# A change to a kernel

A Trainium2 kernel in raw Bass. Each change is traced through the code before it is run; then its result is given, and at the end why.

## The inputs

From the reference program:

~~~python
kernel_name = 'mk_vit_tower_d1_tok_img1024_r4_e381e9'
~~~

The reference program's inputs, by name, type and shape:

~~~text
x: float32 [64, 3, 96, 96]
L0_tok_W: float32 [256, 768]
L0_tok_b: float32 [256]
L0_tok_cls_token: float32 [1, 1, 256]
L0_tok_pos_embedding: float32 [1, 37, 256]
L0_attn_Wq: float32 [256, 1024]
L0_attn_bq: float32 [1024]
L0_attn_Wk: float32 [256, 1024]
L0_attn_bk: float32 [1024]
L0_attn_Wv: float32 [256, 1024]
L0_attn_bv: float32 [1024]
L0_attn_Wo: float32 [1024, 256]
L0_attn_bo: float32 [256]
L0_ffn_q_node_w: float32 [15, 256]
L0_ffn_q_node_b: float32 [15]
L0_ffn_q_w1: float32 [16, 256, 64]
L0_ffn_q_b1: float32 [16, 64]
L0_ffn_q_w2: float32 [16, 64, 256]
L0_ffn_q_b2: float32 [16, 256]
L0_ffn_k_node_w: float32 [15, 256]
L0_ffn_k_node_b: float32 [15]
L0_ffn_k_w1: float32 [16, 256, 64]
L0_ffn_k_b1: float32 [16, 64]
L0_ffn_k_w2: float32 [16, 64, 256]
L0_ffn_k_b2: float32 [16, 256]
L0_ffn_v_node_w: float32 [15, 256]
L0_ffn_v_node_b: float32 [15]
L0_ffn_v_w1: float32 [16, 256, 64]
L0_ffn_v_b1: float32 [16, 64]
L0_ffn_v_w2: float32 [16, 64, 256]
L0_ffn_v_b2: float32 [16, 256]
~~~

## The kernel

This version passes the check below. Parts that the changes do not touch are left out, as marked.

~~~python
import concourse.bass as bass
from concourse import mybir
from contextlib import ExitStack
import numpy as np
IMAGES, CHANNELS, SIDE, PATCH, D = 64, 3, 96, 16, 256
PATCHES = (SIDE // PATCH) ** 2
PER_TILE = 3
ROWS = PER_TILE * (PATCHES + 1) + 1
TILES = -(-IMAGES // PER_TILE)
GT = 4
GROUPS = -(-TILES // GT)
TAIL = TILES - GT * (GROUPS - 1)
W = GT * ROWS
KX = CHANNELS * PATCH * PATCH // 128
KD = D // 128
HEADS, HD = 16, 64
PAIRS = HEADS // 2
INNER = HEADS * HD
TREES, LEAVES, NODES, LEAF_W, DEPTH = 3, 16, 15, 64, 4
HID = LEAVES * LEAF_W
CH = HID // 128
BIG = 2.0 ** 126
EPS = 1e-5
OFF_ROW = 0
ONE_ROW = 48
SEL_ROWS = (0, 64)
XHI, XLO = 0, GT * KX * ROWS
WT = 2 * GT * KX * ROWS
WQ = WT + 2 * KX * D
WSIZE = 2 * KD * INNER
WK, WV, WO = WQ + WSIZE, WQ + 2 * WSIZE, WQ + 3 * WSIZE
ARENA = WO + WSIZE
W1 = [0, WQ, WV]
W2 = [WSIZE, WK, WO]
STAGE = 1024
NODE_W = -1
PIECES, _at = [], 0
_HALVES = [(w, WSIZE // 2, half * STAGE, STAGE) for half in range(2) for w in (WV, WQ, WK, WO)]
_TREES = [(w, WSIZE // 2, half * STAGE, STAGE) for t in range(TREES) for w in (W1[t], W2[t]) for half in range(2)]
for _dst, _size, _off, _n in [(WT, KX * D, 0, STAGE), (WT, KX * D, STAGE, KX * D - STAGE), *_HALVES,
                              (NODE_W, KD * 128, 0, KD * 128), *_TREES]:
    PIECES.append((_at, _n, _dst, _size, _off))
    _at += _n
WT_PIECES = 2
HALF_PIECES = 4
P1_PIECES = WT_PIECES + 2 * HALF_PIECES + 1
SLOTS = 4
CONSTS = 4
CONSTS2 = 5
def first_group(g):
    return isinstance(g, int) and g == 0
def build_program(nc, x, weights, pos, tok, ident, mask, mask_bias, bv, bo, cols, e_mask, b1, b2, steer, out):
    f32, f32r, bf16 = mybir.dt.float32, mybir.dt.float32r, mybir.dt.bfloat16
    ALU, ACT, AX = mybir.AluOpType, mybir.ActivationFunctionType, mybir.AxisListType
    R = ROWS
    HW = GT * R // 2
    with ExitStack() as ctx:
        def sb(name, shape, dt=f32):
            return ctx.enter_context(nc.sbuf_tensor("sb_" + name, shape, dt))
        def sem(name):
            return ctx.enter_context(nc.semaphore(name))
        arena = sb("arena", [128, ARENA], f32r)
        node_w = sb("node_w", [128, 2, KD, 128], f32r)
        xT = sb("xT", [128, 2, KD, W], f32r)
        pairT = sb("pairT", [128, 3, 2, W], f32r)
        e_sb = sb("e_sb", [128, TREES, HID], bf16)
        b2_sb = sb("b2_sb", [128, TREES, D], f32r)
        routeT = sb("routeT", [128, W], bf16)
        selT = sb("selT", [128, W], f32r)
        bitsT = sb("bitsT", [128, W], bf16)
        steer_sb = sb("steer_sb", [128, 256], bf16)
        x_raw = sb("x_raw", [128, GT, KX * R])
        stage = sb("stage", [128, 2, STAGE])
        h_all = sb("h_all", [128, TILES, D])
        xn = sb("xn", [R, GT, D])
        q_pad = sb("q_pad", [128, 2, GT, 2, R])
        k_sb = sb("k_sb", [128, 2, W])
        v_sb = sb("v_sb", [128, 2, GT, D])
        s_sb = sb("s_sb", [R, 2, GT, 2 * R])
        bv_sb = sb("bv_sb", [R, INNER])
        bo_sb = sb("bo_sb", [R, D])
        pos_sb = sb("pos_sb", [R, D])
        mask_sb = sb("mask_sb", [R, R])
        maskb_sb = sb("maskb_sb", [R, R])
        id_sb = sb("id_sb", [128, 128])
        cols_sb = sb("cols_sb", [128, 2 * PAIRS + 3])
        stats = sb("stats", [R, GT, 6])
        mv = sb("mv", [R, GT, 2])
        bearer = sb("bearer", [R, 2])
        std = sb("std", [R, GT])
        rstd = sb("rstd", [R, GT])
        mean2 = sb("mean2", [R, TILES])
        var2 = sb("var2", [R, TILES])
        std2 = sb("std2", [R, TILES])
        rstd2 = sb("rstd2", [R, TILES])
        neg_max = sb("neg_max", [R, GT])
        row_sum = sb("row_sum", [R, GT])
        row_inv = sb("row_inv", [R, GT])
        h_stage = h_all[:, 3 * GT:5 * GT, :].rearrange("p t n -> p (t n)")
        qT = q_pad[:, :, :, :, :].rearrange("p a t b r -> p (a t b r)").rearrange("p (z k w) -> p z k w", z=2, k=KD)
        soft_in = s_sb[:, 0, 0:2, :].rearrange("p a b -> p (a b)")
        probs = s_sb[:, 0, 2:4, :].rearrange("p a b -> p (a b)")
        probsT = s_sb[:, 1, 0:2, :].rearrange("p a b -> p (a b)")
        v2 = v_sb[0:R, 0, :, :]
        out_sb = v_sb[0:R, 1, :, :]
        banks = [ctx.enter_context(nc.psum_tensor(f"bank{i}", [128, 512], f32)) for i in range(8)]
        ring = banks[0:2]
        wo_acc = banks[2:4]
        s_ps = banks[4:6]
        o_ps = banks[6:8]
        hid_ps = banks[2:5]
        down = banks[5:7]
        side = banks[7]
        consts = sem("consts")
        consts2 = sem("consts2")
        pos_ready = sem("pos_ready")
        bias_in = sem("bias_in")
        bias_step = sem("bias_step")
        bias_rows = sem("bias_rows")
        prelude = sem("prelude")
        x_loaded = [sem("x_loaded0"), sem("x_loaded1")]
        staged = [sem(f"staged{i}") for i in range(SLOTS)]
        staged2 = [sem(f"staged2_{i}") for i in range(2)]
        piece_hi = sem("piece_hi")
        piece_lo = sem("piece_lo")
        x_hi = sem("x_hi")
        x_lo = sem("x_lo")
        tok_done = sem("tok_done")
        h_ready = sem("h_ready")
        stat_step = sem("stat_step")
        var_ready = sem("var_ready")
        std_ready = sem("std_ready")
        xn_ready = sem("xn_ready")
        bo_added = sem("bo_added")
        centred = sem("centred")
        t_done = sem("t_done")
        xT_hi = sem("xT_hi")
        xT_lo = sem("xT_lo")
        v_done = sem("v_done")
        v_ready = sem("v_ready")
        q_done = sem("q_done")
        q_ready = sem("q_ready")
        k_done = sem("k_done")
        k_ready = sem("k_ready")
        s_done = sem("s_done")
        s_ready = sem("s_ready")
        o_done = sem("o_done")
        o_hi = sem("o_hi")
        o_lo = sem("o_lo")
        wo_done = sem("wo_done")
        h2_ready = sem("h2_ready")
# ... lines 152 to 173 left out
        def part(base, size, low):
            return arena[:, base + low * size:base + (low + 1) * size]
        def tok_w(k, low):
            return part(WT, KX * D, low)[:, k * D:(k + 1) * D]
        def in_w(base, k, c, n, low):
            at = c // 512 * STAGE + k * 512 + c % 512
            return part(base, KD * INNER, low)[:, at:at + n]
        def out_w(base, c, m, n, low):
            return part(base, CH * D, low)[:, c * D + m:c * D + m + n]
        def piece_dst(i, low):
            _, n, dst, size, off = PIECES[i]
            if dst == NODE_W:
                return node_w[:, low, :, :].rearrange("p k n -> p (k n)")
            return part(dst, size, low)[:, off:off + n]
        def slot(i):
            n = PIECES[i][1]
            if i >= P1_PIECES:
                at, turn = (i - P1_PIECES) % 2, (i - P1_PIECES) // 2 + 1
                return stage[:, at, 0:n], staged2[at], 16 * turn
            at = i % SLOTS
            return ([stage[:, at, 0:n]] if at < 2 else
                    [h_stage[:, (at - 2) * STAGE:(at - 2) * STAGE + n]])[0], staged[at], 16 * (i // SLOTS + 1)
        PRODUCTS = [(0, 0), (0, 1), (1, 0)]
        def tiles_of(g, lo, n):
            return bass.ds(g * GT + lo, n)
        def bank_of(nt, pair):
            return pair if nt == GT else 1
        def for_groups(eng, body):
            body(0, GT, GT)
            with eng.Fori(1, GROUPS - 2) as g:
                body(g, GT, GT)
            body(GROUPS - 2, GT, TAIL)
            body(GROUPS - 1, TAIL, 0)
        block = ctx.enter_context(nc.Block())
        @block.sync
        def _(sp):
            def load_x(g, half):
                sp.dma_start(x_raw[:, 2 * half:2 * half + 2, :],
                             x[tiles_of(g, 2 * half, 2), :, :].rearrange("t p n -> p t n")).then_inc(x_loaded[half], 16)
            def load_piece(i):
                at, n, _, _, _ = PIECES[i]
                dst, arrived, _ = slot(i)
                if i >= SLOTS:
                    sp.wait_ge(piece_lo, i + 1 - SLOTS if i < P1_PIECES else max(P1_PIECES, i - 1))
                sp.dma_start(dst, weights[:, at:at + n]).then_inc(arrived, 16)
            load_piece(0)
            load_x(0, 0)
            load_piece(1)
            load_x(0, 1)
            for i in range(WT_PIECES, SLOTS):
                load_piece(i)
            for dst, src in ((pos_sb, pos), (xn[:, 0, :], tok), (id_sb, ident), (cols_sb, cols)):
                sp.dma_start(dst[:, :], src[:, :]).then_inc(consts, 16)
            for i in range(SLOTS, P1_PIECES):
                load_piece(i)
                if i == SLOTS:
                    for dst, src in ((bo_sb, bo), (bv_sb, bv), (mask_sb, mask), (maskb_sb, mask_bias), (steer_sb, steer)):
                        sp.dma_start(dst[:, :], src[:, :]).then_inc(consts2, 16)
            with sp.Fori(1, GROUPS - 1) as g:
                sp.wait_ge(x_lo, 2 * g)
                load_x(g, 0)
                load_x(g, 1)
            sp.wait_ge(x_lo, 2 * (GROUPS - 1))
            load_x(GROUPS - 1, 0)
            sp.wait_ge(bias_rows, 16 * 3 * TREES)
            for i in range(P1_PIECES, len(PIECES)):
                load_piece(i)
            def store(g, nt):
                sp.wait_ge(out_ready, 2 * g + nt // 2)
                sp.dma_start(out[tiles_of(g, 0, nt), :, :].rearrange("t p n -> p t n"),
                             out_sb[:, 0:nt, :]).then_inc(stored, 16)
            with sp.Fori(0, GROUPS - 1) as g:
                store(g, GT)
            store(GROUPS - 1, TAIL)
            sp.wait_ge(stored, 16 * GROUPS)
        @block.gpsimd
        def _(pool):
            nc.gpsimd.memset(q_pad[:, :, :, :, :], 0.0).then_inc(prelude, 1)
            def split_biases():
                b1_raw = stage[0:TREES, 0, :]
                b2_raw = stage[:, 1, 0:TREES * D]
                b1_parts = [stage[0:TREES, 1, 0:HID // 2].bitcast(bf16), stage[0:TREES, 1, HID // 2:HID].bitcast(bf16)]
                pool.wait_ge(piece_lo, P1_PIECES)
                pool.dma_start(b1_raw, b1[:, :]).then_inc(bias_in, 16)
                pool.dma_start(b2_raw, b2[:, :]).then_inc(bias_in, 16)
                pool.dma_start(e_sb[:, :, :].rearrange("p t n -> p (t n)"), e_mask[:, :]).then_inc(bias_in, 16)
                pool.wait_ge(bias_in, 48)
                b2_all = b2_sb[:, :, :].rearrange("p t n -> p (t n)")
                low = slice(SEL_ROWS[1], 128)
                nc.gpsimd.tensor_copy(b2_all, b2_raw).then_inc(bias_step, 1)
                pool.wait_ge(bias_step, 1)
                nc.gpsimd.tensor_tensor(b2_all[low, :], b2_raw[low, :], b2_all[low, :].bitcast(f32),
                                        ALU.subtract).then_inc(bias_step, 1)
                pool.wait_ge(bias_step, 2)
                for i in range(3):
                    piece = b1_parts[i % 2]
                    if i == 2:
                        pool.wait_ge(bias_rows, 32 * TREES)
                    nc.gpsimd.tensor_copy(piece, b1_raw).then_inc(bias_step, 1)
                    pool.wait_ge(bias_step, 2 * i + 3)
                    for t in range(TREES):
                        pool.dma_start(e_sb[ONE_ROW + i:ONE_ROW + i + 1, t, :], piece[t:t + 1, :]).then_inc(bias_rows, 16)
                    if i < 2:
                        nc.gpsimd.tensor_tensor(b1_raw, b1_raw, piece, ALU.subtract).then_inc(bias_step, 1)
                        pool.wait_ge(bias_step, 2 * i + 4)
            pool.wait_ge(consts2, 16 * CONSTS2)
            def add_bo(g, nt):
                pool.wait_ge(xn_ready, g + 1)
                h = h_all[0:R, tiles_of(g, 0, nt), :]
                nc.gpsimd.tensor_tensor(h, h, bo_sb[:, :].unsqueeze(1).to_broadcast([R, nt, D]), ALU.add).then_inc(bo_added, 1)
            def x_split_lo(g, half):
                pool.wait_ge(x_hi, 2 * g + half + 1)
                n = 2 * KX * R
                nc.gpsimd.tensor_tensor(arena[:, XLO + half * n:XLO + (half + 1) * n],
                                        x_raw[:, 2 * half:2 * half + 2, :].rearrange("p t n -> p (t n)"),
                                        arena[:, XHI + half * n:XHI + (half + 1) * n].bitcast(f32),
                                        ALU.subtract).then_inc(x_lo, 1)
            add_bo(0, GT)
            x_split_lo(1, 0)
# ... lines 293 to 301 left out
            def split_piece(i):
                src, arrived, value = slot(i)
                pool.wait_ge(arrived, value)
                nc.gpsimd.tensor_copy(piece_dst(i, 0), src).then_inc(piece_hi, 1)
                pool.wait_ge(piece_hi, i + 1)
                nc.gpsimd.tensor_tensor(piece_dst(i, 1), src, piece_dst(i, 0).bitcast(f32), ALU.subtract).then_inc(piece_lo, 1)
            def normalise(g, nt):
                pool.wait_ge(rstd2_ready, g + 1)
                pool.wait_ge(t_done, KD * (GROUPS + g))
                cut = tiles_of(g, 0, nt)
                nc.gpsimd.tensor_tensor(xn[:, 0:nt, :], h_all[0:R, cut, :], mean2[:, cut].unsqueeze(2).to_broadcast([R, nt, D]),
                                        ALU.subtract).then_inc(centred, 1)
                pool.wait_ge(centred, g + 1)
                nc.gpsimd.tensor_tensor(xn[:, 0:nt, :], xn[:, 0:nt, :], rstd2[:, cut].unsqueeze(2).to_broadcast([R, nt, D]),
                                        ALU.mult).then_inc(xn_ready, 1)
            normalise(0, GT)
            per = 2
            at = P1_PIECES
            pool.wait_ge(tok_done, 2 * (GROUPS - 1) + TAIL // 2)
            for i in range(at, at + 2 * per):
                split_piece(i)
            pool.wait_ge(q_done, PAIRS * GROUPS)
            pool.wait_ge(k_done, PAIRS * GROUPS)
            for i in range(at + 2 * per, at + 5 * per):
                split_piece(i)
# ... lines 327 to 333 left out
        def _(act):
            def split_hi(i):
                src, arrived, value = slot(i)
                act.wait_ge(arrived, value)
                nc.scalar.activation(piece_dst(i, 0), src, ACT.Copy).then_inc(piece_hi, 1)
            def x_split_hi(g, half):
                act.wait_ge(x_loaded[half], 16 * (g + 1))
                if not first_group(g):
                    act.wait_ge(tok_done, 2 * g)
                n = 2 * KX * R
                nc.scalar.activation(arena[:, XHI + half * n:XHI + (half + 1) * n],
                                     x_raw[:, 2 * half:2 * half + 2, :].rearrange("p t n -> p (t n)"),
                                     ACT.Copy).then_inc(x_hi, 1)
            def root(g, nt):
                act.wait_ge(var_ready, g + 1)
                nc.scalar.activation(std[:, 0:nt], mv[:, 0:nt, 1], ACT.Sqrt).then_inc(std_ready, 1)
            def transposed_hi(n, nt):
                for k in range(KD):
                    act.wait_ge(t_done, KD * n + k + 1)
                    nc.scalar.activation(xT[:, 0, k, 0:nt * R], ring[k][:, 0:nt * R], ACT.Copy).then_inc(xT_hi, 1)
            def q_evac(g, nt, j):
                act.wait_ge(q_done, PAIRS * g + j + 1)
                if j >= 2:
                    act.wait_ge(s_done, 2 * PAIRS * g + nt // 2 * (j - 1))
                for half in range(2):
                    rows = slice(HD * half, HD * (half + 1))
                    last = nc.scalar.activation(q_pad[rows, j % 2, 0:nt, half, :],
                                                ring[0][rows, 0:nt * R].rearrange("p (t r) -> p t r", r=R),
                                                ACT.Identity, bias=cols_sb[rows, j:j + 1])
                last.then_inc(q_ready, 1)
            def o_evac_hi(g, nt, j):
                if j >= 2:
                    act.wait_ge(wo_done, PAIRS * g + j - 1)
                for tp in range(nt // 2):
                    act.wait_ge(o_done, 2 * PAIRS * g + nt // 2 * j + tp + 1)
                    for half in range(2):
                        rows = slice(HD * half, HD * (half + 1))
                        src = o_ps[tp][rows, 0:2 * HW].rearrange("p (t h r) -> p t h r", t=2, h=2)
                        last = nc.scalar.activation(
                            pairT[rows, j % 2, 0, tp * HW:(tp + 1) * HW].rearrange("p (t r) -> p t r", r=R),
                            src[:, :, half, :], ACT.Copy)
                    last.then_inc(o_hi, 1)
# ... lines 376 to 378 left out
            for i in range(2, 6):
                split_hi(i)
            root(0, GT)
            transposed_hi(0, GT)
            for i in range(6, P1_PIECES):
                split_hi(i)
            def attention(g, nt, nxt):
                for j in range(PAIRS + 3):
                    if j < PAIRS:
                        q_evac(g, nt, j)
                    if j in (1, 2) and 2 * (j - 1) < nxt:
                        x_split_hi(g + 1, j - 1)
                    if j == 3 and not first_group(g):
                        root2(g - 1, GT)
                    if j == 6 and nxt:
                        root(g + 1, nxt)
                    if j == 8:
                        transposed_hi(g + 1, nxt or GT)
                    if 2 <= j < PAIRS + 2:
                        o_evac_hi(g, nt, j - 2)
            def root2(g, nt):
                act.wait_ge(var2_ready, g + 1)
                nc.scalar.activation(std2[:, tiles_of(g, 0, nt)], var2[:, tiles_of(g, 0, nt)], ACT.Sqrt).then_inc(std2_ready, 1)
            for_groups(act, attention)
            root2(GROUPS - 1, TAIL)
            def hidden_hi(g, nt, s):
                act.wait_ge(up_done, 3 * CH * g + s + 1)
                if s >= 3:
                    act.wait_ge(down_done, 3 * CH * g + s - 2)
                nc.scalar.activation(pairT[:, s % 3, 0, 0:nt * R], hid_ps[s % 3][:, 0:nt * R], ACT.Relu).then_inc(hid_hi, 1)
            def probs_out(g, nt):
                act.wait_ge(pt_done, g + 1)
                nc.scalar.activation(probsT[:, 0:nt * R], ring[1][0:R, 0:nt * R], ACT.Copy).then_inc(pt_ready, 1)
            def ffn(g, nt, nxt, first=False):
                for s in range(TREES * CH + 2):
                    if s < TREES * CH:
                        hidden_hi(g, nt, s)
                    for tree in range(2):
                        if s == CH * (tree + 1) + 1:
                            act.wait_ge(down_done, 3 * CH * g + CH * (tree + 1))
                            for m in range(KD):
                                last = nc.scalar.activation(qT[:, tree, m, 0:nt * R], down[m][:, 0:nt * R], ACT.Copy)
# ... lines 421 to 427 left out
            def exps(g, nt):
                act.wait_ge(max_ready, g + 1)
                for t in range(nt):
                    last = nc.scalar.activation(probs[:, t * R:(t + 1) * R], soft_in[:, t * R:(t + 1) * R], ACT.Exp,
                                                bias=neg_max[:, t:t + 1], accum_out=row_sum[:, t:t + 1])
                last.then_inc(exp_ready, 1)
# ... lines 434 to 441 left out
        def _(dve):
            def split_lo(i):
                src, _, _ = slot(i)
                dve.wait_ge(piece_hi, i + 1)
                nc.vector.tensor_tensor(piece_dst(i, 1), src, piece_dst(i, 0).bitcast(f32),
                                        ALU.subtract).then_inc(piece_lo, 1)
            def x_split_lo(g, half):
                dve.wait_ge(x_hi, 2 * g + half + 1)
                n = 2 * KX * R
                nc.vector.tensor_tensor(arena[:, XLO + half * n:XLO + (half + 1) * n],
                                        x_raw[:, 2 * half:2 * half + 2, :].rearrange("p t n -> p (t n)"),
                                        arena[:, XHI + half * n:XHI + (half + 1) * n].bitcast(f32),
                                        ALU.subtract).then_inc(x_lo, 1)
            def embed(g, nt):
                for tp in range(nt // 2):
                    dve.wait_ge(tok_done, 2 * g + tp + 1)
                    nc.vector.tensor_tensor(h_all[0:R, tiles_of(g, 2 * tp, 2), :],
                                            ring[bank_of(nt, tp)][0:R, :].rearrange("p (t n) -> p t n", t=2),
                                            pos_sb[:, :].unsqueeze(1).to_broadcast([R, 2, D]), ALU.add).then_inc(h_ready, 1)
            def moments(g, nt):
                base = 0 if first_group(g) else 5 * g - 2
# ... lines 463 to 472 left out
                dve.wait_ge(stat_step, base + 2)
                nc.vector.tensor_scalar(mv[:, 0:nt, 1], mv[:, 0:nt, 1], EPS, None, ALU.add).then_inc(var_ready, 1)
            def normalise(g, nt):
                dve.wait_ge(std_ready, g + 1)
                nc.vector.reciprocal(rstd[:, 0:nt], std[:, 0:nt]).then_inc(stat_step, 1)
                dve.wait_ge(stat_step, 3 if first_group(g) else 5 * g + 1)
                if not first_group(g):
                    dve.wait_ge(t_done, KD * g)
                for t in range(nt):
                    last = nc.vector.tensor_scalar(xn[:, t, :], h_all[0:R, tiles_of(g, t, 1), :].rearrange("p t n -> p (t n)"),
                                                   mv[:, t, 0:1], rstd[:, t:t + 1], ALU.subtract, ALU.mult)
                last.then_inc(xn_ready, 1)
            def transposed_lo(n, nt):
                for k in range(KD):
                    dve.wait_ge(xT_hi, KD * n + k + 1)
                    nc.vector.tensor_tensor(xT[:, 1, k, 0:nt * R], ring[k][:, 0:nt * R],
                                            xT[:, 0, k, 0:nt * R].bitcast(f32), ALU.subtract).then_inc(xT_lo, 1)
            def v_evac(g, nt, quarter):
                if quarter >= 2:
                    dve.wait_ge(o_done, 2 * PAIRS * g + nt // 2 * (2 * quarter - 2))
                for tp in range(nt // 2):
                    dve.wait_ge(v_done, PAIRS * g + nt // 2 * quarter + tp + 1)
                    nc.vector.tensor_tensor(v_sb[0:R, quarter % 2, 2 * tp:2 * tp + 2, :],
                                            ring[bank_of(nt, tp)][0:R, :].rearrange("p (t n) -> p t n", t=2),
                                            bv_sb[:, quarter * D:(quarter + 1) * D].unsqueeze(1).to_broadcast([R, 2, D]),
                                            ALU.add).then_inc(v_ready, 1)
            def k_evac(g, nt, j):
                dve.wait_ge(k_done, PAIRS * g + j + 1)
                if j >= 2:
                    dve.wait_ge(s_done, 2 * PAIRS * g + nt // 2 * (j - 1))
                nc.vector.tensor_scalar(k_sb[:, j % 2, 0:nt * R], ring[1][:, 0:nt * R], cols_sb[:, PAIRS + j:PAIRS + j + 1],
                                        None, ALU.add).then_inc(k_ready, 1)
            def s_evac(g, nt, j):
                if j >= 2:
                    dve.wait_ge(o_done, 2 * PAIRS * g + nt // 2 * (j - 1))
                for tp in range(nt // 2):
                    dve.wait_ge(s_done, 2 * PAIRS * g + nt // 2 * j + tp + 1)
                    nc.vector.tensor_tensor(s_sb[:, j % 2, 2 * tp:2 * tp + 2, :].rearrange("p t (h r) -> p (t h) r", h=2),
                                            s_ps[tp][0:R, 0:2 * HW].rearrange("p (b r) -> p b r", r=R),
                                            mask_sb[:, :].unsqueeze(1).to_broadcast([R, 4, R]), ALU.mult).then_inc(s_ready, 1)
            def o_evac_lo(g, nt, j):
                for tp in range(nt // 2):
                    dve.wait_ge(o_hi, 2 * PAIRS * g + nt // 2 * j + tp + 1)
                    for half in range(2):
                        rows = slice(HD * half, HD * (half + 1))
                        src = o_ps[tp][rows, 0:2 * HW].rearrange("p (t h r) -> p t h r", t=2, h=2)
                        cut = slice(tp * HW, (tp + 1) * HW)
                        last = nc.vector.tensor_tensor(
                            pairT[rows, j % 2, 1, cut].rearrange("p (t r) -> p t r", r=R), src[:, :, half, :],
                            pairT[rows, j % 2, 0, cut].bitcast(f32).rearrange("p (t r) -> p t r", r=R), ALU.subtract)
                    last.then_inc(o_lo, 1)
            def residual(g, nt):
                dve.wait_ge(wo_done, PAIRS * (g + 1))
                dve.wait_ge(bo_added, g + 1)
                for tp in range(nt // 2):
                    h = h_all[0:R, tiles_of(g, 2 * tp, 2), :]
                    nc.vector.tensor_tensor(h, wo_acc[tp][0:R, :].rearrange("p (t n) -> p t n", t=2), h, ALU.add).then_inc(h2_ready, 1)
            def moments2(g, nt):
                dve.wait_ge(h2_ready, 2 * g + nt // 2)
# ... lines 532 to 542 left out
                nc.vector.tensor_copy(mean2[:, tiles_of(g, 0, nt)], mv[:, 0:nt, 0])
                nc.vector.tensor_scalar(var2[:, tiles_of(g, 0, nt)], mv[:, 0:nt, 1], EPS, None, ALU.add).then_inc(var2_ready, 1)
            def invert2(g, nt):
                dve.wait_ge(std2_ready, g + 1)
                nc.vector.reciprocal(rstd2[:, tiles_of(g, 0, nt)], std2[:, tiles_of(g, 0, nt)]).then_inc(rstd2_ready, 1)
# ... lines 548 to 552 left out
            dve.wait_ge(consts, 16 * CONSTS)
            nc.vector.tensor_tensor(pos_sb[:, :], pos_sb[:, :], xn[:, 0, :], ALU.add).then_inc(pos_ready, 1)
            dve.wait_ge(pos_ready, 1)
            embed(0, GT)
            moments(0, GT)
            for i in (4, 5):
                split_lo(i)
            normalise(0, GT)
            transposed_lo(0, GT)
            for i in range(6, P1_PIECES):
                split_lo(i)
            dve.wait_ge(consts2, 16 * CONSTS2)
            def attention(g, nt, nxt):
                for j in range(PAIRS + 3):
                    if j < PAIRS:
                        if j % 2 == 0:
                            v_evac(g, nt, j // 2)
                        if j == 5 and nxt:
                            embed(g + 1, nxt)
                        k_evac(g, nt, j)
                    if j == 0 and not first_group(g):
                        residual(g - 1, GT)
                    if j == 2 and not first_group(g):
                        moments2(g - 1, GT)
                    if j == 4 and not first_group(g):
                        invert2(g - 1, GT)
                    if j == 8:
                        transposed_lo(g + 1, nxt or GT)
                    if 1 <= j < PAIRS + 1:
                        s_evac(g, nt, j - 1)
                    if 2 <= j < PAIRS + 2:
                        o_evac_lo(g, nt, j - 2)
                    if j == 5 and nxt:
                        moments(g + 1, nxt)
                    if j == 6 and nxt:
                        normalise(g + 1, nxt)
# ... lines 589 to 592 left out
            def route_bits(g, nt):
                dve.wait_ge(score_done, g + 1)
                nc.vector.tensor_scalar(bitsT[:, 0:nt * R], side[:, 0:nt * R], cols_sb[:, 2 * PAIRS:2 * PAIRS + 1], 0.0,
                                        ALU.add, ALU.is_ge).then_inc(bits_ready, 1)
            def route(g, nt):
                for n, (dst, src) in enumerate(((routeT, ring[1]), (selT, side))):
                    dve.wait_ge(count_done, 2 * g + n + 1)
                    nc.vector.tensor_scalar(dst[:, 0:nt * R], src[:, 0:nt * R], cols_sb[:, 2 * PAIRS + 1 + n:2 * PAIRS + 2 + n],
                                            None, ALU.is_ge).then_inc(route_ready, 1)
            def hidden_lo(g, nt, s):
                dve.wait_ge(hid_hi, 3 * CH * g + s + 1)
                nc.vector.scalar_tensor_tensor(pairT[:, s % 3, 1, 0:nt * R], hid_ps[s % 3][:, 0:nt * R], 0.0,
                                               pairT[:, s % 3, 0, 0:nt * R].bitcast(f32), ALU.max, ALU.subtract).then_inc(hid_lo, 1)
            def softmax_in(g, nt):
                dve.wait_ge(att_done, g + 1)
                nc.vector.scalar_tensor_tensor(soft_in[:, 0:nt * R].rearrange("p (t r) -> p t r", r=R),
                                               ring[0][0:R, 0:nt * R].rearrange("p (t r) -> p t r", r=R), float(D) ** -0.5,
                                               maskb_sb[:, :].unsqueeze(1).to_broadcast([R, nt, R]),
                                               ALU.mult, ALU.add).then_inc(soft_step, 1)
                dve.wait_ge(soft_step, 3 * g + 1)
                nc.vector.tensor_reduce(row_inv[:, 0:nt], soft_in[:, 0:nt * R].rearrange("p (t r) -> p t r", r=R),
                                        AX.X, ALU.max).then_inc(soft_step, 1)
                dve.wait_ge(soft_step, 3 * g + 2)
                nc.vector.tensor_scalar(neg_max[:, 0:nt], row_inv[:, 0:nt], -1.0, None, ALU.mult).then_inc(max_ready, 1)
# ... lines 617 to 657 left out
        def _(pe):
            def embed(g, nt):
                for t in range(nt):
                    if t % 2 == 0:
                        pe.wait_ge(x_lo, 2 * g + t // 2 + 1)
                    for k in range(KX):
                        for n, (a, b) in enumerate(PRODUCTS):
                            at = (XLO if a else XHI) + t * KX * R + k * R
                            last = nc.tensor.matmul(ring[bank_of(nt, t // 2)][0:R, t % 2 * D:(t % 2 + 1) * D], arena[:, at:at + R],
                                                    tok_w(k, b), start=(k == n == 0), stop=(k == KX - 1 and n == 2),
                                                    skip_group_check=True)
                    if t % 2:
                        last.then_inc(tok_done, 1)
            def turn(n, nt):
                pe.wait_ge(xn_ready, n + 1)
                for k in range(KD):
                    for t in range(nt):
                        last = nc.tensor.transpose(ring[k][:, t * R:(t + 1) * R], xn[:, t, k * 128:(k + 1) * 128],
                                                   id_sb[0:R, 0:R])
                    last.then_inc(t_done, 1)
            def values(g, nt, quarter):
                if quarter == 0:
                    pe.wait_ge(xT_lo, KD * (g + 1))
                for t in range(nt):
                    bank = bank_of(nt, t // 2)
                    if t % 2 == 0 and quarter:
                        pe.wait_ge(k_ready if bank else q_ready, PAIRS * g + 2 * quarter)
                    n = 0
                    for k in range(KD):
# ... lines 687 to 693 left out
            def project(g, nt, j, bank, base, done):
                n = 0
                for k in range(KD):
                    for a, b in PRODUCTS:
                        last = nc.tensor.matmul(ring[bank][:, 0:nt * R], in_w(base, k, 128 * j, 128, a),
                                                xT[:, b, k, 0:nt * R], start=(n == 0), stop=(n == 5))
                        n += 1
                last.then_inc(done, 1)
            def scores(g, nt, j):
                pe.wait_ge(q_ready, PAIRS * g + j + 1)
                pe.wait_ge(k_ready, PAIRS * g + j + 1)
                for t in range(nt):
                    if t % 2 == 0:
                        if j:
                            pe.wait_ge(s_ready, 2 * PAIRS * g + nt // 2 * (j - 1) + t // 2 + 1)
                    last = nc.tensor.matmul(s_ps[t // 2][0:R, t % 2 * 2 * R:(t % 2 + 1) * 2 * R],
                                            k_sb[:, j % 2, t * R:(t + 1) * R],
                                            q_pad[:, j % 2, t, :, :].rearrange("p h r -> p (h r)"),
                                            start=True, stop=True, skip_group_check=True)
                    if t % 2:
                        last.then_inc(s_done, 1)
            def mix(g, nt, j):
                pe.wait_ge(v_ready, PAIRS * g + nt // 2 * (j // 2 + 1))
                for t in range(nt):
                    if t % 2 == 0:
                        pe.wait_ge(s_ready, 2 * PAIRS * g + nt // 2 * j + t // 2 + 1)
                        if j:
                            pe.wait_ge(o_lo, 2 * PAIRS * g + nt // 2 * (j - 1) + t // 2 + 1)
                    last = nc.tensor.matmul(o_ps[t // 2][:, t % 2 * 2 * R:(t % 2 + 1) * 2 * R],
                                            v_sb[0:R, j // 2 % 2, t, j % 2 * 128:(j % 2 + 1) * 128],
                                            s_sb[:, j % 2, t, :], start=True, stop=True, skip_group_check=True)
                    if t % 2:
                        last.then_inc(o_done, 1)
            def project_out(g, nt, j):
                pe.wait_ge(o_lo, 2 * PAIRS * g + nt // 2 * (j + 1))
                if j == 0 and not first_group(g):
                    pe.wait_ge(h2_ready, 2 * g)
                for t in range(nt):
                    for n, (a, b) in enumerate(PRODUCTS):
                        last = nc.tensor.matmul(wo_acc[t // 2][0:R, t % 2 * D:(t % 2 + 1) * D],
                                                pairT[:, j % 2, a, t * R:(t + 1) * R], out_w(WO, j, 0, D, b),
                                                start=(j == 0 and n == 0 and t % 2 == 0),
                                                stop=(j == PAIRS - 1 and n == 2), skip_group_check=True)
                last.then_inc(wo_done, 1)
            def node_scores(g, nt):
                pe.wait_ge(xT_lo, KD * (GROUPS + g + 1))
                n = 0
                for k in range(KD):
                    for a, b in PRODUCTS:
                        last = nc.tensor.matmul(side[:, 0:nt * R], node_w[:, a, k, :], xT[:, b, k, 0:nt * R],
                                                start=(n == 0), stop=(n == 5))
                        n += 1
                last.then_inc(score_done, 1)
            def path_counts(g, nt):
                pe.wait_ge(bits_ready, g + 1)
                nc.tensor.matmul(ring[1][:, 0:nt * R], steer_sb[:, 0:128], bitsT[:, 0:nt * R],
                                 start=True, stop=True).then_inc(count_done, 1)
                nc.tensor.matmul(side[:, 0:nt * R], steer_sb[:, 128:256], bitsT[:, 0:nt * R],
                                 start=True, stop=True).then_inc(count_done, 1)
            pe.wait_ge(piece_lo, WT_PIECES)
            embed(0, GT)
            pe.wait_ge(consts, 16 * CONSTS)
            turn(0, GT)
            pe.wait_ge(prelude, 1)
            def attention(g, nt, nxt):
                for j in range(PAIRS + 3):
                    if first_group(g) and j in (0, PAIRS // 2):
                        pe.wait_ge(piece_lo, WT_PIECES + (HALF_PIECES if j else 0) + 3)
                    if first_group(g) and j in (3, 3 + PAIRS // 2):
                        pe.wait_ge(piece_lo, WT_PIECES + (HALF_PIECES if j > 3 else 0) + 4)
                    if j < PAIRS:
                        if j % 2 == 0:
                            values(g, nt, j // 2)
                        if j == 5 and nxt:
                            pe.wait_ge(q_ready, PAIRS * g + j)
                            pe.wait_ge(k_ready, PAIRS * g + j)
                            embed(g + 1, nxt)
                        if j % 2 == 0 and nt == GT:
                            pe.wait_ge(v_ready, PAIRS * g + j + 1)
                        elif j == 5 and nxt == GT:
                            pe.wait_ge(h_ready, 2 * (g + 1) + 1)
                        elif j:
                            pe.wait_ge(q_ready, PAIRS * g + j)
                        project(g, nt, j, 0, WQ, q_done)
                        if j % 2 == 0:
                            pe.wait_ge(v_ready, PAIRS * g + nt // 2 * (j // 2 + 1))
                        elif j == 5 and nxt:
                            pe.wait_ge(h_ready, 2 * (g + 1) + nxt // 2)
                        else:
                            pe.wait_ge(k_ready, PAIRS * g + j)
                        project(g, nt, j, 1, WK, k_done)
                    if j == 8:
                        pe.wait_ge(q_ready, PAIRS * (g + 1))
                        pe.wait_ge(k_ready, PAIRS * (g + 1))
                        turn(g + 1, nxt or GT)
                    if 1 <= j < PAIRS + 1:
                        scores(g, nt, j - 1)
                    if 2 <= j < PAIRS + 2:
                        mix(g, nt, j - 2)
                    if j >= 3:
                        project_out(g, nt, j - 3)
# ... lines 795 to 838 left out
            def attend(g, nt):
                pe.wait_ge(down_q, 2 * (g + 1))
                for t in range(nt):
                    for k in range(KD):
                        last = nc.tensor.matmul(ring[0][0:R, t * R:(t + 1) * R], qT[:, 0, k, t * R:(t + 1) * R],
                                                qT[:, 1, k, t * R:(t + 1) * R], start=(k == 0), stop=(k == KD - 1),
                                                skip_group_check=True)
                last.then_inc(att_done, 1)
            def turn_probs(g, nt):
                pe.wait_ge(exp_ready, g + 1)
                for t in range(nt):
                    last = nc.tensor.transpose(ring[1][0:R, t * R:(t + 1) * R], probs[:, t * R:(t + 1) * R], id_sb[0:R, 0:R])
                last.then_inc(pt_done, 1)
            def weigh(g, nt):
                pe.wait_ge(pt_ready, g + 1)
                pe.wait_ge(down_v, g + 1)
                for t in range(nt):
                    last = nc.tensor.matmul(ring[t // 2][0:R, t % 2 * D:(t % 2 + 1) * D], probsT[:, t * R:(t + 1) * R],
                                            v2[:, t, :], start=True, stop=True, skip_group_check=True)
                    if t % 2:
                        last.then_inc(av_done, 1)
# ... lines 860 to 896 left out
def launch_arrays(i):
# ... lines 898 to 905 left out
    def chunks(w):
        return w.reshape(-1, 128, w.shape[1]).transpose(1, 0, 2).reshape(128, -1)
    def by_halves(w):
        return w.reshape(KD, 128, 2, 512).transpose(1, 2, 0, 3).reshape(128, -1)
    def padded(w, rows):
        return np.concatenate([w, np.zeros((rows - w.shape[0],) + w.shape[1:], w.dtype)])
# ... lines 912 to 925 left out
    pos[0, :patch_rows] = np.tile(p[1:], (PER_TILE, 1))
# ... lines 927 to 957 left out
    return dict(
        x=xt.reshape(TILES, 128, -1), weights=weights, pos=pos[0], tok=pos[1], ident=np.eye(128, dtype=f),
        mask=np.where(same, f(HD ** -0.5), f(0)), mask_bias=np.where(same, f(0), f(-1e30)),
        bv=np.tile(i["L0_attn_bv"], (ROWS, 1)), bo=np.tile(i["L0_attn_bo"], (ROWS, 1)), cols=cols.astype(f),
        e_mask=e_mask.reshape(128, -1).astype(bf), b1=np.stack([i[f"L0_ffn_{c}_b1"].reshape(-1) for c in trees]),
        b2=b2.reshape(128, -1), steer=steer.reshape(128, -1).astype(bf))
def kernel(**inputs):
# ... lines 965 to 968 left out
    args = {k: nc.dram_tensor(k, a.shape, mybir.dt.from_np(a.dtype), kind="ExternalInput").ap() for k, a in arrays.items()}
    out = nc.dram_tensor("out", (TILES, ROWS, D), mybir.dt.float32, kind="ExternalOutput").ap()
# ... lines 971 to 976 left out
~~~

## The check

Each version is built for the chip and then run in the instruction-level simulator with its race detector on. The run must end, and the outputs must be finite and agree with the reference within bounds. A version can fail by a data race, a semaphore race, a deadlock, NaN or inf, wrong values, a read of memory that it has not written, or a refusal by the build. The simulator fills memory that was never written with NaN and refuses most reads of bytes that still belong to an earlier tile. The race detector takes semaphore waits and drains, with what follows from them, as order. Queue order serves between TensorE's matmuls and transposes, except in the row-tile case below; on another engine it does not order a compute instruction's write after an earlier compute instruction's read, whatever the distance. It also counts as data races, when nothing orders them, two engines on one PSUM bank and 32-partition quadrant, reads included; two matmuls from different row tiles of one tiling mode into one bank and quadrant; and two Pool instructions in which different Q7 cores both read or both write the same 16 partitions, the cores being counted from each operand's start partition. A wait on an engine's compute instruction covers its earlier compute instructions. Most reads of SBUF or PSUM bytes last written under another tensor's name are refused, padding included.

## Change 1, to the kernel above

~~~diff
--- before.py
+++ after.py
@@ -45,6 +45,7 @@
 HALF_PIECES = 4
 P1_PIECES = WT_PIECES + 2 * HALF_PIECES + 1
 SLOTS = 4
+EARLY = P1_PIECES + 4
 CONSTS = 4
 CONSTS2 = 5
 def first_group(g):
@@ -70,13 +71,13 @@
         bitsT = sb("bitsT", [128, W], bf16)
         steer_sb = sb("steer_sb", [128, 256], bf16)
         x_raw = sb("x_raw", [128, GT, KX * R])
-        stage = sb("stage", [128, 2, STAGE])
+        x_flat = x_raw[:, :, :].rearrange("p t n -> p (t n)")
         h_all = sb("h_all", [128, TILES, D])
         xn = sb("xn", [R, GT, D])
-        q_pad = sb("q_pad", [128, 2, GT, 2, R])
-        k_sb = sb("k_sb", [128, 2, W])
+        q_pad = sb("q_pad", [128, 2, 2, GT, 2, R], f32r)
+        k_high = sb("k_high", [128, 2, W], f32r)
         v_sb = sb("v_sb", [128, 2, GT, D])
-        s_sb = sb("s_sb", [R, 2, GT, 2 * R])
+        s_sb = sb("s_sb", [128, 2, GT, 2 * R])
         bv_sb = sb("bv_sb", [R, INNER])
         bo_sb = sb("bo_sb", [R, D])
         pos_sb = sb("pos_sb", [R, D])
@@ -97,10 +98,13 @@
         row_sum = sb("row_sum", [R, GT])
         row_inv = sb("row_inv", [R, GT])
         h_stage = h_all[:, 3 * GT:5 * GT, :].rearrange("p t n -> p (t n)")
-        qT = q_pad[:, :, :, :, :].rearrange("p a t b r -> p (a t b r)").rearrange("p (z k w) -> p z k w", z=2, k=KD)
-        soft_in = s_sb[:, 0, 0:2, :].rearrange("p a b -> p (a b)")
-        probs = s_sb[:, 0, 2:4, :].rearrange("p a b -> p (a b)")
-        probsT = s_sb[:, 1, 0:2, :].rearrange("p a b -> p (a b)")
+        k_low = pairT[:, 2, :, :]
+        v_stage = v_sb[:, :, :, :].rearrange("p a t n -> p a (t n)")
+        s_stage = s_sb[:, :, :, :].rearrange("p a t n -> p (a t n)")
+        qT = x_flat[:, 0:2 * KD * W].rearrange("p (z k w) -> p z k w", z=2, k=KD)
+        soft_in = s_sb[0:R, 0, 0:2, :].rearrange("p a b -> p (a b)")
+        probs = s_sb[0:R, 0, 2:4, :].rearrange("p a b -> p (a b)")
+        probsT = s_sb[0:R, 1, 0:2, :].rearrange("p a b -> p (a b)")
         v2 = v_sb[0:R, 0, :, :]
         out_sb = v_sb[0:R, 1, :, :]
         banks = [ctx.enter_context(nc.psum_tensor(f"bank{i}", [128, 512], f32)) for i in range(8)]
@@ -121,6 +125,7 @@
         x_loaded = [sem("x_loaded0"), sem("x_loaded1")]
         staged = [sem(f"staged{i}") for i in range(SLOTS)]
         staged2 = [sem(f"staged2_{i}") for i in range(2)]
+        staged3 = [sem(f"staged3_{i}") for i in range(2)]
         piece_hi = sem("piece_hi")
         piece_lo = sem("piece_lo")
         x_hi = sem("x_hi")
@@ -139,6 +144,8 @@
         v_done = sem("v_done")
         v_ready = sem("v_ready")
         q_done = sem("q_done")
+        q_hi = sem("q_hi")
+        k_hi = sem("k_hi")
         q_ready = sem("q_ready")
         k_done = sem("k_done")
         k_ready = sem("k_ready")
@@ -187,12 +194,16 @@
             return part(dst, size, low)[:, off:off + n]
         def slot(i):
             n = PIECES[i][1]
-            if i >= P1_PIECES:
-                at, turn = (i - P1_PIECES) % 2, (i - P1_PIECES) // 2 + 1
-                return stage[:, at, 0:n], staged2[at], 16 * turn
-            at = i % SLOTS
-            return ([stage[:, at, 0:n]] if at < 2 else
-                    [h_stage[:, (at - 2) * STAGE:(at - 2) * STAGE + n]])[0], staged[at], 16 * (i // SLOTS + 1)
+            if i < P1_PIECES:
+                at, arrived, turn = i % SLOTS, staged, i // SLOTS + 1
+                dst = v_stage[:, at, 0:n] if at < 2 else h_stage[:, (at - 2) * STAGE:(at - 2) * STAGE + n]
+            elif i < EARLY:
+                at, arrived, turn = (i - P1_PIECES) % 2, staged2, (i - P1_PIECES) // 2 + 1
+                dst = x_flat[:, at * STAGE:at * STAGE + n]
+            else:
+                at, arrived, turn = (i - EARLY) % 2, staged3, (i - EARLY) // 2 + 1
+                dst = (v_stage[:, 1, 0:n], s_stage[:, 0:n])[at]
+            return dst, arrived[at], 16 * turn
         PRODUCTS = [(0, 0), (0, 1), (1, 0)]
         def tiles_of(g, lo, n):
             return bass.ds(g * GT + lo, n)
@@ -213,8 +224,10 @@
             def load_piece(i):
                 at, n, _, _, _ = PIECES[i]
                 dst, arrived, _ = slot(i)
-                if i >= SLOTS:
-                    sp.wait_ge(piece_lo, i + 1 - SLOTS if i < P1_PIECES else max(P1_PIECES, i - 1))
+                if SLOTS <= i < P1_PIECES:
+                    sp.wait_ge(piece_lo, i + 1 - SLOTS)
+                if P1_PIECES + 2 <= i < EARLY or i >= EARLY + 2:
+                    sp.wait_ge(piece_lo, i - 1)
                 sp.dma_start(dst, weights[:, at:at + n]).then_inc(arrived, 16)
             load_piece(0)
             load_x(0, 0)
@@ -235,8 +248,11 @@
                 load_x(g, 1)
             sp.wait_ge(x_lo, 2 * (GROUPS - 1))
             load_x(GROUPS - 1, 0)
-            sp.wait_ge(bias_rows, 16 * 3 * TREES)
-            for i in range(P1_PIECES, len(PIECES)):
+            sp.wait_ge(x_lo, 2 * (GROUPS - 1) + 1)
+            for i in range(P1_PIECES, EARLY):
+                load_piece(i)
+            sp.wait_ge(o_done, PAIRS * (2 * (GROUPS - 1) + TAIL // 2))
+            for i in range(EARLY, len(PIECES)):
                 load_piece(i)
             def store(g, nt):
                 sp.wait_ge(out_ready, 2 * g + nt // 2)
@@ -248,11 +264,11 @@
             sp.wait_ge(stored, 16 * GROUPS)
         @block.gpsimd
         def _(pool):
-            nc.gpsimd.memset(q_pad[:, :, :, :, :], 0.0).then_inc(prelude, 1)
+            nc.gpsimd.memset(q_pad[:, :, :, :, :, :].bitcast(f32), 0.0).then_inc(prelude, 1)
             def split_biases():
-                b1_raw = stage[0:TREES, 0, :]
-                b2_raw = stage[:, 1, 0:TREES * D]
-                b1_parts = [stage[0:TREES, 1, 0:HID // 2].bitcast(bf16), stage[0:TREES, 1, HID // 2:HID].bitcast(bf16)]
+                b1_raw = h_stage[0:TREES, 0:HID]
+                b2_raw = h_stage[:, STAGE:STAGE + TREES * D]
+                b1_parts = [h_stage[0:TREES, STAGE + i * HID // 2:STAGE + (i + 1) * HID // 2].bitcast(bf16) for i in range(2)]
                 pool.wait_ge(piece_lo, P1_PIECES)
                 pool.dma_start(b1_raw, b1[:, :]).then_inc(bias_in, 16)
                 pool.dma_start(b2_raw, b2[:, :]).then_inc(bias_in, 16)
@@ -351,16 +367,19 @@
                 for k in range(KD):
                     act.wait_ge(t_done, KD * n + k + 1)
                     nc.scalar.activation(xT[:, 0, k, 0:nt * R], ring[k][:, 0:nt * R], ACT.Copy).then_inc(xT_hi, 1)
-            def q_evac(g, nt, j):
+            def qk_evac_hi(g, nt, j):
                 act.wait_ge(q_done, PAIRS * g + j + 1)
                 if j >= 2:
                     act.wait_ge(s_done, 2 * PAIRS * g + nt // 2 * (j - 1))
                 for half in range(2):
                     rows = slice(HD * half, HD * (half + 1))
-                    last = nc.scalar.activation(q_pad[rows, j % 2, 0:nt, half, :],
+                    last = nc.scalar.activation(q_pad[rows, 0, j % 2, 0:nt, half, :],
                                                 ring[0][rows, 0:nt * R].rearrange("p (t r) -> p t r", r=R),
                                                 ACT.Identity, bias=cols_sb[rows, j:j + 1])
-                last.then_inc(q_ready, 1)
+                last.then_inc(q_hi, 1)
+                act.wait_ge(k_done, PAIRS * g + j + 1)
+                nc.scalar.activation(k_high[:, j % 2, 0:nt * R], ring[1][:, 0:nt * R], ACT.Identity,
+                                     bias=cols_sb[:, PAIRS + j:PAIRS + j + 1]).then_inc(k_hi, 1)
             def o_evac_hi(g, nt, j):
                 if j >= 2:
                     act.wait_ge(wo_done, PAIRS * g + j - 1)
@@ -385,7 +404,7 @@
             def attention(g, nt, nxt):
                 for j in range(PAIRS + 3):
                     if j < PAIRS:
-                        q_evac(g, nt, j)
+                        qk_evac_hi(g, nt, j)
                     if j in (1, 2) and 2 * (j - 1) < nxt:
                         x_split_hi(g + 1, j - 1)
                     if j == 3 and not first_group(g):
@@ -496,18 +515,26 @@
                                             ring[bank_of(nt, tp)][0:R, :].rearrange("p (t n) -> p t n", t=2),
                                             bv_sb[:, quarter * D:(quarter + 1) * D].unsqueeze(1).to_broadcast([R, 2, D]),
                                             ALU.add).then_inc(v_ready, 1)
-            def k_evac(g, nt, j):
-                dve.wait_ge(k_done, PAIRS * g + j + 1)
-                if j >= 2:
-                    dve.wait_ge(s_done, 2 * PAIRS * g + nt // 2 * (j - 1))
-                nc.vector.tensor_scalar(k_sb[:, j % 2, 0:nt * R], ring[1][:, 0:nt * R], cols_sb[:, PAIRS + j:PAIRS + j + 1],
-                                        None, ALU.add).then_inc(k_ready, 1)
+            def qk_evac_lo(g, nt, j):
+                dve.wait_ge(q_hi, PAIRS * g + j + 1)
+                for half in range(2):
+                    rows = slice(HD * half, HD * (half + 1))
+                    last = nc.vector.scalar_tensor_tensor(q_pad[rows, 1, j % 2, 0:nt, half, :],
+                                                          ring[0][rows, 0:nt * R].rearrange("p (t r) -> p t r", r=R),
+                                                          cols_sb[rows, j:j + 1],
+                                                          q_pad[rows, 0, j % 2, 0:nt, half, :].bitcast(f32),
+                                                          ALU.add, ALU.subtract)
+                last.then_inc(q_ready, 1)
+                dve.wait_ge(k_hi, PAIRS * g + j + 1)
+                nc.vector.scalar_tensor_tensor(k_low[:, j % 2, 0:nt * R], ring[1][:, 0:nt * R],
+                                               cols_sb[:, PAIRS + j:PAIRS + j + 1], k_high[:, j % 2, 0:nt * R].bitcast(f32),
+                                               ALU.add, ALU.subtract).then_inc(k_ready, 1)
             def s_evac(g, nt, j):
                 if j >= 2:
                     dve.wait_ge(o_done, 2 * PAIRS * g + nt // 2 * (j - 1))
                 for tp in range(nt // 2):
                     dve.wait_ge(s_done, 2 * PAIRS * g + nt // 2 * j + tp + 1)
-                    nc.vector.tensor_tensor(s_sb[:, j % 2, 2 * tp:2 * tp + 2, :].rearrange("p t (h r) -> p (t h) r", h=2),
+                    nc.vector.tensor_tensor(s_sb[0:R, j % 2, 2 * tp:2 * tp + 2, :].rearrange("p t (h r) -> p (t h) r", h=2),
                                             s_ps[tp][0:R, 0:2 * HW].rearrange("p (b r) -> p b r", r=R),
                                             mask_sb[:, :].unsqueeze(1).to_broadcast([R, 4, R]), ALU.mult).then_inc(s_ready, 1)
             def o_evac_lo(g, nt, j):
@@ -562,14 +589,17 @@
             for i in range(6, P1_PIECES):
                 split_lo(i)
             dve.wait_ge(consts2, 16 * CONSTS2)
+            dve.wait_ge(piece_lo, P1_PIECES)
             def attention(g, nt, nxt):
                 for j in range(PAIRS + 3):
                     if j < PAIRS:
                         if j % 2 == 0:
                             v_evac(g, nt, j // 2)
                         if j == 5 and nxt:
+                            if not first_group(g):
+                                dve.wait_ge(bias_rows, 16 * 3 * TREES)
                             embed(g + 1, nxt)
-                        k_evac(g, nt, j)
+                        qk_evac_lo(g, nt, j)
                     if j == 0 and not first_group(g):
                         residual(g - 1, GT)
                     if j == 2 and not first_group(g):
@@ -706,10 +736,11 @@
                     if t % 2 == 0:
                         if j:
                             pe.wait_ge(s_ready, 2 * PAIRS * g + nt // 2 * (j - 1) + t // 2 + 1)
-                    last = nc.tensor.matmul(s_ps[t // 2][0:R, t % 2 * 2 * R:(t % 2 + 1) * 2 * R],
-                                            k_sb[:, j % 2, t * R:(t + 1) * R],
-                                            q_pad[:, j % 2, t, :, :].rearrange("p h r -> p (h r)"),
-                                            start=True, stop=True, skip_group_check=True)
+                    for n, (a, b) in enumerate(PRODUCTS):
+                        last = nc.tensor.matmul(s_ps[t // 2][0:R, t % 2 * 2 * R:(t % 2 + 1) * 2 * R],
+                                                (k_low if a else k_high)[:, j % 2, t * R:(t + 1) * R],
+                                                q_pad[:, b, j % 2, t, :, :].rearrange("p h r -> p (h r)"),
+                                                start=(n == 0), stop=(n == 2), skip_group_check=True)
                     if t % 2:
                         last.then_inc(s_done, 1)
             def mix(g, nt, j):
@@ -721,7 +752,7 @@
                             pe.wait_ge(o_lo, 2 * PAIRS * g + nt // 2 * (j - 1) + t // 2 + 1)
                     last = nc.tensor.matmul(o_ps[t // 2][:, t % 2 * 2 * R:(t % 2 + 1) * 2 * R],
                                             v_sb[0:R, j // 2 % 2, t, j % 2 * 128:(j % 2 + 1) * 128],
-                                            s_sb[:, j % 2, t, :], start=True, stop=True, skip_group_check=True)
+                                            s_sb[0:R, j % 2, t, :], start=True, stop=True, skip_group_check=True)
                     if t % 2:
                         last.then_inc(o_done, 1)
             def project_out(g, nt, j):
~~~

### Trace

1. The hunks in order.
- `EARLY = P1_PIECES + 4` = 15, since P1_PIECES = 2+8+1 = 11.
- `stage` goes and `x_flat` views x_raw. q_pad gains a high/low axis in f32r, k_sb becomes `k_high`, and s_sb gets 128 partitions.
- Views: `k_low` in pairT[2], `v_stage` in v_sb, `s_stage` in s_sb, and qT moved into x_flat.
- Semaphores staged3, q_hi and k_hi are added.
- `slot`, `load_piece` and the sync tail get new regions and waits.
- The memset and `split_biases` are retargeted, the latter into h_stage (h_all tiles 12..19).
- q and k evacuation is split between ScalarE (high) and VectorE (low).
- VectorE gets waits on piece_lo and bias_rows.
- `scores` makes three products; `mix` and `s_evac` slice 0:R.

2. Sizes. R = 112, W = 448, TILES = 22, GROUPS = 6, TAIL = 2. q_pad grows from 7168 to 14336 bytes per partition and stage frees 8192, so space falls by 1024. x_flat holds 2688 floats; qT takes 1792 and two slots take 2048. s_stage holds 1792 and a piece takes at most 1024. v_stage[:, a] holds exactly 1024. All views fit.

3. Phase-1 staging in v_sb. Pieces 0,1,4,5,8,9 use v_stage; 2,3,6,7,10 use h_stage. Can `v_evac(0)` overwrite a piece still being read? `dve.wait_ge(piece_lo, P1_PIECES)` stands before attention. Each low split follows its high split through piece_hi, so piece_lo = 11 covers both readers. VectorE's splits 4 to 10 come earlier on its own queue, so this wait cannot starve on them. Slot reuse: piece 4 waits piece_lo 1, piece 10 waits 7. Ordered.

4. `split_biases` in h_stage. It waits piece_lo 11, so tiles 12..19 are free of pieces. b1_parts spans 512 floats per part, or 1024 bf16 = HID. Part 0 overlaps b2_raw, but bias_step 2 is awaited before the first piece is written. Who next writes tiles 12..19? `embed(3)`, at g=2. From g=1 VectorE waits `bias_rows, 16 * 3 * TREES` = 144, all nine row DMAs; the last three were issued after bias_step 7, which covers the Pool reads. embed(1) and embed(2) touch tiles 4..11 only.
Could this wait hang? It needs split_biases issued before Pool work that depends on later groups. Its call is among the left-out Pool lines; the peeled `add_bo(0, GT)` and `x_split_lo(1, 0)` fit an early call, but this is not shown.

5. The bias_rows wait removed from sync. Did later users of e_sb and b2_sb lean on it? VectorE now waits 144 at g=1 before embed(2), whose h_ready TensorE awaits. TensorE's later e_sb reads are therefore behind it, and behind bias_in and bias_step through Pool's waits.

6. Early pieces 11..14 in x_flat. Sync waits x_lo 11 = 2·5+1: groups 0..4 give two each and the tail one. Both x_raw halves have been read, the high readers through x_hi. Piece 13 reuses slot 0 after piece_lo 12, and 14 reuses slot 1 after 13. Each arrival semaphore has one DMA in flight, with values 16 and 32. Then qT: ScalarE first writes it at s = 9 after down_done 8, so tree 0's down products are complete; these need pieces 13 and 14. The piece wait is in left-out code, but it existed before since those products read the weights.

7. Late pieces 15..22. Sync waits o_done = 8·(10+1) = 88; full groups add 16 each and the tail 8, giving 88. The last mix has then read v_sb and s_sb. Pieces 15,17,19,21 use v_stage[1]; 16,18,20,22 use s_stage. Piece 17 waits piece_lo 16 and 18 waits 17, matching reuse. Is there a cycle? Mix needs no late piece; TensorE's last `turn(6)` needs Pool's `normalise(0)`, which precedes Pool's piece work. No cycle.

8. Late staging against its aliases. out_sb is v_sb[1]; output follows `weigh`, which waits down_v, hence tree 2's complete products and piece 21. s_stage overlaps soft_in (floats 0..447), probs (448..895) and part of probsT. Could `softmax_in(0)` write while piece 22 (tree 2's second W2 half) is staged? att_done needs down_q 2, which covers trees 0 and 1 only. Whether `attend(0)` is issued after TensorE waited for piece 22 lies in left-out ffn. If attend precedes that wait and no other wait of VectorE's covers piece 22, it is a race; the printed lines do not settle it.

9. Query and key halves. ScalarE writes q high, increments q_hi, then waits k_done and writes k_high. VectorE waits q_hi, reads ring[0], increments q_ready; then k_hi, ring[1], k_ready. The PSUM page makes simultaneous two-engine access to one bank and quadrant an error; each bank is handed over by semaphore, and while ScalarE reads ring[1] VectorE reads ring[0]. TensorE reuses ring[0] after q_ready and ring[1] after k_ready, which now cover both readers.

10. Buffer reuse. At j=2 ScalarE waits s_done for scores(0), which had waited q_ready and k_ready, so VectorE's reads of the high parts are over as well. VectorE's low writes inherit that through q_hi. At j=0 of the next group, q_done comes from a projection after scores 7 on TensorE. k_low is pairT[2], while attention uses pairT[0] and [1]; FFN step s=2 writes it after up_done, later than every score. Closed.

11. New waiting chain. VectorE step j needs ScalarE step j, which needs ScalarE's end of j-1 and scores(j-2). At j=5, `moments` ends VectorE's step; ScalarE's `root` at j=6 needs only that, and VectorE's `normalise` at the end of 6 needs that root. root2 at 3 needs moments2 from 2, and invert2 follows at 4. TensorE's embed at 5 needs q_ready and k_ready 5, given in step 4. No circle.

12. Operand legality. The new VectorE instruction has one PSUM tensor, one SBUF tensor and a pointer scalar, the latter two starting at the same partition (0 or 64). The VectorE page's warning about differing quadrants is not triggered. Value: (q+bias)−high. The memset goes through a float32 view and zeroes both padding halves; prelude precedes TensorE's attention, and ScalarE follows via q_done. Whether a builder check objects to a float32 writer for f32r operands the Trainium skill does not say.

13. Scores. Per t the three products run consecutively with start only at n=0. The second t's start clears bits in the same bank, per the PSUM page, but the first t's sum is complete and data stays. Columns reach 448. s_done rises after the odd t.

14. Weighing. No printed line gives a fault. The riskiest new access is s_stage under softmax, whose order rests partly on left-out ffn; next is h_stage, closed by the bias_rows wait. The memset view is a smaller doubt. The forecast is a pass, with a race on s_sb as the main alternative.

Verdict before the run: it passes the check (chance of passing: 68 in 100).

### Result

The version passed the check.

## Why change 1 passed

A near version failed with a data race:

~~~text
RaceCondition: Single-core race (core 0)
WRITE(sb_v_sb) without proper synchronization with prior op READ(sb_v_sb) which is DVE instruction #32, but this WRITE is only synchronized with DVE instructions through #30.
Prior Instruction I-1313 : DVE TensorTensor wait:S[piece_hi]>=9 out=[dt.float32r@sb_arena_set+15616:[[24832, 128], [1, 1024]]] in=[dt.float32@sb_v_sb_set:[[2048, 128], [1, 1024]], dt.float32@sb_arena_set+13568:[[24832, 128], [1, 1024]]] op=AluOpType.subtract  update:S[piece_lo]++1
[cut]
~~~

From that version to this one:

~~~diff
--- before.py
+++ after.py
@@ -590,4 +590,5 @@
                 split_lo(i)
             dve.wait_ge(consts2, 16 * CONSTS2)
+            dve.wait_ge(piece_lo, P1_PIECES)
             def attention(g, nt, nxt):
                 for j in range(PAIRS + 3):
@@ -596,4 +597,6 @@
                             v_evac(g, nt, j // 2)
                         if j == 5 and nxt:
+                            if not first_group(g):
+                                dve.wait_ge(bias_rows, 16 * 3 * TREES)
                             embed(g + 1, nxt)
                         qk_evac_lo(g, nt, j)
~~~

Phase-one pieces now land in `v_stage`, a view of `v_sb`, whose first attention write is VectorE's own `v_evac`. That is the easiest place to break: `split_lo` reads the staged piece and `v_evac` later overwrites it on the same engine. By the check's rule, queue order outside TensorE does not order a compute instruction's write after an earlier compute instruction's read.

The near version shows it. Its prior read waits `S[piece_hi]>=9`, reads 1024 floats at the start of `sb_v_sb` and combines them with arena offset 13568, which is `WK` + 1024. That is `split_lo(8)`, since piece 8 uses slot 0. The cut message does not name the writer; it is likely `v_evac` at quarter 0. "Only synchronized ... through #30" likely means piece 6: piece 10 is loaded after `piece_lo` 7, and its high split reaches VectorE through `piece_hi`.

`dve.wait_ge(piece_lo, P1_PIECES)` waits for all 11 low splits, pieces 8 and 9 included. In the kernel before the change, slots 0 and 1 lay in `stage`, which `v_evac` never wrote.

The other differing line waits `bias_rows` 144 before `embed(2)`. It guards `h_stage`, tiles 12 to 19, which `embed(3)` first overwrites. The message does not reach that place; a run lacking only this line: not run.

On a chip. No chip run of this version is shown, and a pass in the simulator leaves that open.

The trace in hindsight. Step 3 decided it: `piece_lo` = 11 covers the readers of `v_stage`, though it does not state that VectorE's queue leaves its own read and later write unordered. Step 4 rightly closes the `h_stage` hazard with 144 = 16·9. In simulation and build, the pass settles step 4's doubt about a hang, step 8's doubt about piece 22 under `softmax_in`, and step 12's about the float32 memset view. Step 4 rested partly on left-out Pool lines, steps 6 and 8 on left-out ffn. Step 14 ranks `s_stage` as riskiest; the near run shows `v_sb` breaking first.

To carry over. When a staging buffer is moved into a tensor that VectorE later writes, look for a semaphore wait that covers VectorE's own last reads of the staged data, since the check does not accept queue order there.
